# A change to a kernel

A Trainium2 kernel in raw Bass. Each change is traced through the code before it is run; then its result is given, and at the end why.

## The inputs

From the reference program:

~~~python
kernel_name = 'mk_decoder_preln_d1_seqx_r4_4a2bb2'
~~~

The reference program's inputs, by name, type and shape:

~~~text
x: float32 [16, 256, 256]
ctx_1024: float32 [16, 77, 256]
L0_attn_w_cq: float32 [256, 96]
L0_attn_g_qnorm: float32 [96]
L0_attn_w_dq_nope: float32 [96, 512]
L0_attn_w_dq_rope: float32 [96, 1024]
L0_attn_w_ckv: float32 [256, 32]
L0_attn_g_kvnorm: float32 [32]
L0_attn_w_dk_nope: float32 [32, 512]
L0_attn_w_dv: float32 [32, 512]
L0_attn_w_krope: float32 [256, 64]
L0_attn_w_imp: float32 [256, 1]
L0_attn_w_selk: float32 [256, 1536]
L0_attn_w_selv: float32 [256, 512]
L0_attn_w_wink: float32 [256, 1536]
L0_attn_w_winv: float32 [256, 512]
L0_attn_w_gate: float32 [256, 3]
L0_attn_w_proj: float32 [512, 256]
L0_xattn_Wq: float32 [256, 256]
L0_xattn_bq: float32 [256]
L0_xattn_Wk: float32 [256, 256]
L0_xattn_bk: float32 [256]
L0_xattn_Wv: float32 [256, 256]
L0_xattn_bv: float32 [256]
L0_xattn_Wo: float32 [256, 256]
L0_xattn_bo: float32 [256]
L0_ffn_w_gate: float32 [768, 256]
L0_ffn_w_up: float32 [768, 256]
L0_ffn_w_down: float32 [256, 768]
~~~

## The kernel

This version passes the check below. Parts that the changes do not touch are left out, as marked.

~~~python
from contextlib import ExitStack
import numpy as np
import concourse.bass as bass
from concourse import mybir
ALU = mybir.AluOpType
ACT = mybir.ActivationFunctionType
AX = mybir.AxisListType
F32 = mybir.dt.float32
BF16 = mybir.dt.bfloat16
P = 128
B, T, C = 16, 256, 256
TT, CT = T // P, C // P
HEADS, GROUP = 16, 4
GROUPS = HEADS // GROUP
PART = 32
# ... lines 16 to 18 left out
KEEP = 64
# ... lines 20 to 22 left out
XD = C // HEADS
XH = P // XD
INNER = 768
IT = INNER // P
# ... lines 27 to 43 left out
    def __init__(self, sem, per, first=0):
        self.sem, self.per, self.first = sem, per, first
    def wait(self, eng, b, k):
        assert k + self.first > 0
        eng.wait_ge(self.sem, b * self.per + k + self.first)
    def wait_all(self, eng, passes):
        eng.wait_ge(self.sem, passes * self.per + self.first)
def build(nc, io):
    with ExitStack() as outer:
        x1_dram = nc.dram_tensor("x1_scratch", (B, P, TT * C), F32, kind="Internal").ap()
        h_dram = nc.dram_tensor("h_scratch", (B, P, CT * T), F32, kind="Internal").ap()
        x2_dram = nc.dram_tensor("x2_scratch", (B, P, TT * C), F32, kind="Internal").ap()
        u_dram = nc.dram_tensor("u_scratch", (B, P, IT * T), F32, kind="Internal").ap()
        ident = outer.enter_context(nc.sbuf_tensor("ident", [P, P], F32))
        hmax = outer.enter_context(nc.sbuf_tensor("hmax", [P, 1], F32))
        self_attention(nc, io, x1_dram, ident, hmax)
        cross_attention(nc, io, x1_dram, h_dram, x2_dram, ident, hmax)
        feed_forward(nc, io, h_dram, x2_dram, u_dram, ident, hmax)
def self_attention(nc, io, x1_dram, ident, hmax):
    with ExitStack() as ctx:
        def sb(name, shape, dt=F32):
            return ctx.enter_context(nc.sbuf_tensor(name, shape, dt))
        def signal(name, per=1, first=0):
            return Signal(ctx.enter_context(nc.semaphore("s_" + name)), per, first)
        def prime(eng, *signals):
            for s in signals:
                eng.sem_inc(s.sem, s.first)
# ... lines 71 to 80 left out
        w_proj = sb("w_proj", [P, GROUPS, C])
# ... lines 82 to 86 left out
        before = sb("before", [P, TT, T])
# ... lines 88 to 91 left out
        xin = sb("xin", [P, TT, C])
        xres = sb("x_residual", [P, TT, C])
        stats = sb("stats", [P, TT, 6])
        meanvar = sb("meanvar", [P, TT, 2])
        vareps = sb("vareps", [P, TT])
        rstd = sb("rstd", [P, TT])
        xn = sb("xn", [P, TT, C])
        xnT = sb("xnT", [P, CT, T])
# ... lines 100 to 131 left out
        x1 = sb("x1", [P, TT, C])
        ps = ctx.enter_context(nc.psum_tensor("ps", [P, 8, 512], F32))
        flat = ps[:, 0:4, :].rearrange("p a b -> p (a b)")
        b4, b5, bO, bM = ps[:, 4, :], ps[:, 5, :], ps[:, 6, :], ps[:, 7, :]
        loads = [
# ... lines 137 to 141 left out
            (ident, "ident"),
# ... lines 143 to 151 left out
        s_xn = signal("ln_done", 2, first=1)
        s_xnT_ps = signal("xnT_ps", 1)
        s_xnT = signal("xnT", 1)
# ... lines 155 to 182 left out
        s_s = signal("scores", HEADS)
# ... lines 184 to 196 left out
        ahead = {
            4: ([], ["stats"]),
            6: ([], ["norm"]),
            8: (["xnT"], ["lat"]),
# ... lines 201 to 225 left out
        def bank_read(eng, b, step):
            if step == "xnT":
                s_xnT.wait(eng, b, 1)
# ... lines 229 to 255 left out
        def _(sp):
            prime(sp, *s_group, s_out)
            for tile, name in loads:
                src = io[name]
                dims = len(tile.shape)
                dst = tile[:, :] if dims == 2 else tile[:, :, :] if dims == 3 else tile[:, :, :, :]
                sp.dma_start(dst, src).then_inc(s_w.sem, 16)
# ... lines 263 to 272 left out
            def row(b, nxt):
                if nxt:
                    s_xn.wait(sp, b + 1, 0)
# ... lines 276 to 294 left out
        def _(pe):
            prime(pe, s_selT_ps)
            pe.wait_ge(s_w.sem, 16 * len(loads))
            pe.wait_ge(s_init.sem, 5)
            def normed_transposes(b):
                s_xn.wait(pe, b, 2)
                for i in range(TT):
                    for c in range(CT):
                        m = pe.transpose(halves[:, c, i * P:(i + 1) * P], xn[:, i, c * P:(c + 1) * P], ident[:, :])
                m.then_inc(s_xnT_ps.sem, 1)
            def latents(b):
                for i in range(TT):
                    for c in range(CT):
                        m = pe.matmul(bM[:, i * T:i * T + LC], xnT[:, c, i * P:(i + 1) * P], w_lat[:, c, :],
                                      start=(c == 0), stop=(c == CT - 1))
                m.then_inc(s_lat_ps.sem, 1)
            def importance(b):
                for c in range(CT):
                    m = pe.matmul(bM[:, 0:T], w_imp[:, c, :], xnT[:, c, :], start=(c == 0), stop=(c == CT - 1))
# ... lines 314 to 319 left out
            def latent_transposes(b):
                s_nlat.wait(pe, b, 4)
                for i in range(TT):
                    m = pe.transpose(bM[:, i * P:(i + 1) * P], nlat[:, i, :], ident[:, :])
                m.then_inc(s_nT_ps.sem, 1)
            def shared_key(b):
                for part in range(2):
                    for c in range(CT):
                        m = pe.matmul(halves[:, part, :], w_kr[:, c, part * P:(part + 1) * P],
                                      xnT[:, c, :], start=(c == 0), stop=(c == CT - 1))
# ... lines 330 to 336 left out
            def selected(b):
                s_pick.wait(pe, b, 2)
                for c in range(CT):
                    for i in range(TT):
                        m = pe.matmul(bM[:, c * KEEP:(c + 1) * KEEP], xn[:, i, c * P:(c + 1) * P],
                                      pick[:, i, :], start=(i == 0), stop=(i == TT - 1))
                m.then_inc(s_selT_ps.sem, 1)
            def head_values(b, k):
                i = k % 2
                if k < 2:
                    for c in range(CT):
                        m = pe.matmul(bM, xnT[:, c, i * P:(i + 1) * P], w_winv[:, c, :], start=(c == 0),
# ... lines 349 to 356 left out
            def task(b, g, n):
                col = lambda part: slice((g * PARTS + part) * P, (g * PARTS + part + 1) * P)
                if n == 0:
                    for part in (1, 2):
                        for c in range(CT):
                            m = pe.matmul(halves[:, part - 1, :], w_win[:, c, col(part)], xnT[:, c, :],
                                          start=(c == 0), stop=(c == CT - 1))
                elif n == 1:
                    pe.matmul(halves[:, 0, :], w_kn[:, g * P:(g + 1) * P], nT[:, :], start=True, stop=True)
                    for c in range(CT):
                        m = pe.matmul(halves[:, 1, :], w_win[:, c, col(0)], xnT[:, c, :],
# ... lines 368 to 378 left out
            makes = {"xnT": normed_transposes, "lat": latents, "srow": importance, "gate": gate_logits,
# ... lines 380 to 394 left out
            def scores(b, h):
# ... lines 396 to 419 left out
            def transposes(b, h):
# ... lines 421 to 427 left out
                for to, at in ((b4[:, 0:P], w0), (b4[:, P:2 * P], w1), (b4[:, 2 * P:3 * P], b0),
                               (b4[:, 3 * P:4 * P], b1), (b5[:, 0:P], w1 + P), (b5[:, P:2 * P], b1 + P)):
                    pe.transpose(to, p[:, at:at + P], ident[:, :])
                pe.transpose(b5[0:KEEP, 2 * P:3 * P], p[:, e0:e0 + KEEP], ident[:, :])
                pe.transpose(b5[0:KEEP, 3 * P:4 * P], p[:, e1:e1 + KEEP], ident[:, :]).then_inc(s_pt_ps.sem, 1)
# ... lines 433 to 448 left out
            def projection(b):
                s_o.wait(pe, b, GROUPS)
                for i in range(TT):
                    for g in range(GROUPS):
                        m = pe.matmul(bO[:, i * C:(i + 1) * C], OT[:, g, i * P:(i + 1) * P], w_proj[:, g, :],
                                      start=(g == 0), stop=(g == GROUPS - 1))
                m.then_inc(s_proj.sem, 1)
            def row(b, nxt):
                before = (b, (1, 3))
                for h in range(SLOTS):
                    before = make(steps(b, h, 0, nxt), before)
                    if h < HEADS:
                        scores(b, h)
# ... lines 462 to 472 left out
        def _(act):
            act.wait_ge(s_w.sem, 16 * len(loads))
            act.wait_ge(s_init.sem, 5)
            def copy(out, src, sig, scale=1.0):
                act.activation(out, src, ACT.Copy, scale=scale).then_inc(sig.sem, 1)
            def nope_copies(b, g, n):
                s_task_ps.wait(act, b, 4 * g + n + 1)
                gg = g % 2
                if n == 1:
                    s_group[gg].wait(act, b, GDMA * (g // 2))
                    act.activation(st[:, gg, 0, BC0:BC0 + T], halves[:, 0, :], ACT.Copy)
                    copy(st[:, gg, 0, WC0:WC0 + T], halves[:, 1, :], s_copy)
                if n == 3:
                    copy(st[:, gg, 0, QC:QC + T], halves[:, 0, :], s_copy, scale=DK ** -0.5)
                    copy(st[:, gg, 0, SC0:SC0 + KEEP], bM[:, T:T + KEEP], s_copy)
            def take(todo):
                for b, step in todo:
                    if step == "xnT":
                        s_xnT_ps.wait(act, b, 1)
                        copy(xnT[:, :, :].rearrange("p a b -> p (a b)"), bM, s_xnT)
                    elif step == "lat":
                        s_lat_ps.wait(act, b, 1)
                        copy(lat[:, :, :], halves[:, :, 0:LC], s_lat)
# ... lines 496 to 502 left out
                    elif step == "selT":
                        s_selT_ps.wait(act, b, 1)
                        copy(selT[:, :, :].rearrange("p a b -> p (a b)"), bM[:, 0:CT * KEEP], s_selT)
                    elif step in ("value0", "value1", "value2", "value3", "value4"):
                        k = int(step[5:])
                        s_v_ps.wait(act, b, k + 1)
                        rows = KEEP if k == 4 else P
                        copy(V[0:rows, k, :], bM[0:rows, :], s_v)
                    elif isinstance(step, tuple) and step[1] in (1, 3):
                        nope_copies(b, *step)
            def exps(b, h):
# ... lines 514 to 526 left out
            def evacuate(b, h):
                s_pt_ps.wait(act, b, h + 1)
                act.activation(PT[:, h % GROUP, 2 * T:3 * T], b5[:, 0:T], ACT.Copy)
                copy(PT[0:KEEP, h % GROUP, 3 * T:4 * T], b5[0:KEEP, T:2 * T], s_ptb)
            def row(b, nxt):
                for h in range(SLOTS):
                    take(steps(b, h, 0, nxt))
                    take(steps(b, h, 1, nxt))
                    if h < HEADS:
                        exps(b, h)
                    if values_due(h) is not None:
                        s_o_ps.wait(act, b, values_due(h) + 1)
                        copy(OT[:, values_due(h), :], bO[:, 0:T], s_o)
# ... lines 540 to 546 left out
        def _(pool):
            prime(pool, s_rot)
# ... lines 549 to 555 left out
            def inverse_root(b, k, out, src, n, ready, done):
                ready.wait(pool, b, k)
                pool.tensor_tensor(out, src, minus_half[:, 0:n], ALU.pow).then_inc(done.sem, 1)
# ... lines 559 to 562 left out
            def take(todo):
                for b, step in todo:
                    if step == "stats":
                        inverse_root(b, 1, rstd[:, :], vareps[:, :], TT, s_ve, s_rstd)
                    elif step == "ms":
                        inverse_root(b, 4, rlat[:, :, :].rearrange("p a b -> p (a b)"),
# ... lines 569 to 580 left out
            def scale(b, h):
                s_coef.wait(pool, b, h + 1)
                pool.tensor_tensor(held[:, 1 + h % 2:2 + h % 2], minus_half[:, 0:1], minus_half[:, 1:2], ALU.add)
                for i in (1, 0):
                    for a in (WIN, BASE, SEL):
# ... lines 586 to 588 left out
                        pool.tensor_scalar(p, p, coef[:, h % 2, c:c + 1], 1.0, ALU.mult, ALU.mult)\
# ... lines 590 to 601 left out
        def _(dve):
            prime(dve, s_x1, s_xn)
# ... lines 604 to 607 left out
            def statistics(b):
# ... lines 609 to 613 left out
                for i in range(TT):
                    dve.bn_aggr(meanvar[:, i, :], stats[:, i, :]).then_inc(s_mv.sem, 1)
                s_mv.wait(dve, b, 2)
                dve.tensor_scalar(vareps[:, :], meanvar[:, :, 1], LN_EPS, None, ALU.add).then_inc(s_ve.sem, 1)
            def norm(b):
                s_rstd.wait(dve, b, 1)
                s_selT_ps.wait(dve, b, 0)
                for i in range(TT):
                    dve.tensor_scalar(xn[:, i, :], xin[:, i, :], meanvar[:, i, 0:1], rstd[:, i:i + 1],
                                      ALU.subtract, ALU.mult).then_inc(s_xn.sem, 1)
            def mean_squares(b):
                s_lat.wait(dve, b, 1)
                s_rot.wait(dve, b, 0)
                for k, (i, n, a, z) in enumerate(latent_parts):
                    if k:
                        s_ms.wait(dve, b, k)
                    dve.tensor_tensor_reduce(sq[:, 0, 0:z - a], lat[:, i, a:z], lat[:, i, a:z],
                                             1.0 / (z - a), RMS_EPS, ALU.mult, ALU.add,
                                             ms[:, i, n:n + 1]).then_inc(s_ms.sem, 1)
            def normed_latents(b):
                s_rlat.wait(dve, b, 1)
                for i, n, a, z in latent_parts:
                    dve.tensor_scalar(nlat[:, i, a:z], lat[:, i, a:z], rlat[:, i, n:n + 1], None,
                                      ALU.mult).then_inc(s_nlat.sem, 1)
            def own_importance(b):
                s_srow.wait(dve, b, 1)
                for i in range(TT):
                    dve.tensor_tensor_reduce(junk[:, i, 0:P], srow[:, i * P:(i + 1) * P], ident[:, :], 1.0,
                                             0.0, ALU.mult, ALU.add, scol[:, i:i + 1]).then_inc(s_rankop.sem, 1)
            def ties(b):
# ... lines 644 to 647 left out
                for i in range(TT):
                    s_rankop.wait(dve, b, 3 + i)
                    dve.tensor_tensor_reduce(junk[:, i, :], junk[:, i, :], before[:, i, :], 1.0, 0.0,
                                             ALU.mult, ALU.add, tie[:, i:i + 1]).then_inc(s_rankop.sem, 1)
            def larger(b):
# ... lines 653 to 656 left out
                for i in range(TT):
                    s_rankop.wait(dve, b, 7 + i)
                    dve.tensor_reduce(cnt[:, i:i + 1], junk[:, i, :], AX.X, ALU.add)\
# ... lines 660 to 664 left out
            def pick_columns(b):
# ... lines 666 to 668 left out
                for i in range(TT):
                    dve.tensor_scalar(pick[:, i, :], iota64[:, :], rank[:, i:i + 1], chosen[:, i:i + 1],
                                      ALU.is_equal, ALU.mult).then_inc(s_pick.sem, 1)
            def products(b, k, src, table, width, scale=None):
# ... lines 673 to 676 left out
                dve.scalar_tensor_tensor(rot1[:, :, 0:width], src, one, cos, ALU.mult, ALU.mult)
                dve.scalar_tensor_tensor(rot2[:, 0, 0:width], src[:, 1, :], -one, sin, ALU.mult, ALU.mult)
                dve.scalar_tensor_tensor(rot2[:, 1, 0:width], src[:, 0, :], one, sin, ALU.mult, ALU.mult)\
# ... lines 680 to 690 left out
            takes = {"stats": statistics, "norm": norm, "ms": mean_squares, "nlat": normed_latents,
                     "scol": own_importance, "ties": ties, "larger": larger, "rank": pick_columns}
            def take(todo):
                for b, step in todo:
# ... lines 695 to 699 left out
                    elif step == "gate":
                        s_gate_ps.wait(dve, b, 1)
                        dve.tensor_reduce(gmax[:, :], bM[:, 0:3], AX.X, ALU.max, negate=True)\
                            .then_inc(s_gmax.sem, 1)
                    elif step == "gate_done":
# ... lines 705 to 707 left out
                        dve.tensor_scalar(gate[:, :], gexp[:, :], ginv[:, 0:1], None, ALU.mult)\
# ... lines 709 to 714 left out
            def maxima(b, h):
# ... lines 716 to 721 left out
                dve.tensor_reduce(m[:, 0:2], both(S1, T, T + KEEP), AX.X, ALU.max, negate=True)\
                    .then_inc(s_max.sem, 1)
                dve.tensor_reduce(m[:, 3:5], both(S0, P, P + KEEP), AX.X, ALU.max, negate=True)\
                    .then_inc(s_max.sem, 1)
                sel = S[:, S1 + T:S0 + P + KEEP].rearrange("p (a k) -> p a k", k=KEEP)
                dve.tensor_reduce(m[:, 2:6:3], sel[:, 0:8:7, :], AX.X, ALU.max, negate=True)\
                    .then_inc(s_max.sem, 1)
            def coefficients(b, h):
# ... lines 730 to 735 left out
                s_rinv.wait(dve, b, h + 1)
                dve.tensor_tensor(coef[:, h % 2, :].rearrange("p (a k) -> p a k", a=2),
                                  rinv[:, h % 2, :].rearrange("p (a k) -> p a k", a=2),
                                  gate[:, :].unsqueeze(1).to_broadcast([P, 2, 3]), ALU.mult)\
                    .then_inc(s_coef.sem, 1)
            def evacuate(b, h):
                s_pt_ps.wait(dve, b, h + 1)
                dve.tensor_copy(PT[:, h % GROUP, 0:2 * T], b4).then_inc(s_pta.sem, 1)
            def row(b, nxt):
                for h in range(SLOTS):
                    take(steps(b, h, 0, nxt))
                    if h < HEADS:
                        maxima(b, h)
                    take(steps(b, h, 1, nxt))
                    if 1 <= h <= HEADS:
                        coefficients(b, h - 1)
                    if LAG <= h < HEADS + LAG:
                        evacuate(b, h - LAG)
                s_proj.wait(dve, b, 1)
                s_xres.wait(dve, b, 16)
                s_out.wait(dve, b, 0)
                dve.tensor_tensor(x1[:, :, :].rearrange("p a b -> p (a b)"), bO,
                                  xres[:, :, :].rearrange("p a b -> p (a b)"), ALU.add).then_inc(s_x1.sem, 1)
            take([(0, s) for s in first_row])
            with dve.Fori(0, B - 1) as b:
                row(b, True)
            row(B - 1, False)
def cross_attention(nc, io, x1_dram, h_dram, x2_dram, ident, hmax):
    with ExitStack() as ctx:
        def sb(name, shape, dt=F32):
            return ctx.enter_context(nc.sbuf_tensor(name, shape, dt))
        def two(name, shape):
            return [sb(name + "_%d" % r, shape) for r in range(2)]
        def signals(name, per=1, first=0):
            return [Signal(ctx.enter_context(nc.semaphore("s_%s_%d" % (name, r))), per, first)
                    for r in range(2)]
        def prime(eng, *pairs):
            for pair in pairs:
                for s in pair:
                    eng.sem_inc(s.sem, s.first)
        w_x = sb("w_x", [P, 4, CT, C])
        own16 = sb("own16", [P, XH])
        xb = sb("xb", [P, 2, CT])
        xrow = sb("xrow", [P, 2, C])
        minus_half = sb("minus_half2", [P, TT])
        x1 = two("x1", [P, TT, C])
        x1b = two("x1b", [P, TT, C])
        ctxT = two("ctxT", [P, CT, CTX])
        stats = two("stats2", [P, 2, TT, 6])
        meanvar = two("meanvar2", [P, 2, TT, 2])
# ... lines 786 to 792 stand in the diff
        Vz = two("Vz", [CTX, HEADS // 2, 2, 2, XD])
        q2 = two("q2", [P, CT, T])
        nmax2 = two("nmax2", [P, HEADS])
        P2 = two("P2", [P, TT, HEADS, CTX])
        rs2 = two("rs2", [P, TT, HEADS])
        ri2 = two("ri2", [P, TT, HEADS])
        PT2 = two("PT2", [P, HEADS, T])
        O2T = two("O2T", [P, CT, T])
        x2 = two("x2", [P, TT, C])
        hT = two("hT", [P, CT, T])
        hm = two("hm", [P, 1])
        ps = ctx.enter_context(nc.psum_tensor("ps_x", [P, 8, 512], F32))
        bank = lambda r, n: ps[:, 4 * r + n, :]
        loads = [(w_x, "w_x"), (own16, "own16"), (xb, "xb"), (xrow, "xrow")]
        s_w = ctx.enter_context(nc.semaphore("s_x_weights"))
        s_init = ctx.enter_context(nc.semaphore("s_x_init"))
# ... lines 809 to 835 stand in the diff
        s_hmax = Signal(ctx.enter_context(nc.semaphore("s_h_running_max")), 2, first=1)
        s_out = signals("x_stored", 32, first=1)
        PAIRS = B // 2
        STAGES = 10
        def rows(eng, early, first, second):
            def period(old, new, nxt):
                for k in range(STAGES):
                    for row, stages in ((old, second), (new, first), (nxt, early)):
                        if row:
                            for step in stages.get(k, []):
                                step(*row)
            period(None, None, (0, 0))
            period(None, (0, 0), (0, 1))
            with eng.Fori(0, PAIRS - 1) as b:
                period((b, 0), (b, 1), (b + 1, 0))
                period((b, 1), (b + 1, 0), (b + 1, 1))
            period((PAIRS - 1, 0), (PAIRS - 1, 1), None)
            period((PAIRS - 1, 1), None, None)
        def tile(step, i):
            return lambda b, r: step(b, r, i)
        block = ctx.enter_context(nc.Block())
        @block.sync
        def _(sp):
            prime(sp, s_out)
            for tile, name in loads:
                dims = len(tile.shape)
                dst = tile[:, :] if dims == 2 else tile[:, :, :] if dims == 3 else tile[:, :, :, :]
                sp.dma_start(dst, io[name]).then_inc(s_w, 16)
            def load(b, r):
                s_x1b[r].wait(sp, b, 0)
# ... lines 866 to 879 stand in the diff
                load(0, r)
            with sp.Fori(0, PAIRS - 1) as b:
                for r in range(2):
                    load(b + 1, r)
                    store(b, r)
            for r in range(2):
                store(PAIRS - 1, r)
            for r in range(2):
# ... lines 888 to 894 stand in the diff
                s_t2[r].wait(pe, b, 0)
                for f in range(CT):
# ... lines 897 to 920 stand in the diff
                        m = pe.matmul(bank(r, 3)[:, f * T:(f + 1) * T], w_x[:, 0, c, f * P:(f + 1) * P],
                                      xnT[r][:, c, :], start=(c == 0), stop=(c == CT - 1))
# ... lines 923 to 933 stand in the diff
                                      Kbd[r][:, f, 4 * n:4 * n + 4, :].rearrange("p a b -> p (a b)"),
                                      start=True, stop=True)
# ... lines 936 to 942 stand in the diff
                        s_t2[r].wait(pe, b, k - 1)
                    for m4 in range(4):
                        m = pe.transpose(bank(r, n % 2)[0:CTX, m4 * P:(m4 + 1) * P],
                                         P2[r][:, i, 4 * n + m4, :], ident[:, :])
                    m.then_inc(s_t2_ps[r].sem, 1)
            def values(b, r):
                s_t2[r].wait(pe, b, 8)
                for w in range(2):
                    for pair in range(HEADS // 2):
                        j, f = pair % 4, pair // 4
                        m = pe.matmul(bank(r, 2)[32 * j:32 * (j + 1), f * T:(f + 1) * T],
                                      Vz[r][:, pair, w, :, :].rearrange("p a b -> p (a b)"),
                                      PT2[r][0:CTX, 2 * pair + w, :], start=(w == 0 and f == 0), stop=(w == 1),
                                      skip_group_check=True)
                m.then_inc(s_o2_ps[r].sem, 1)
            def output(b, r):
                s_o2[r].wait(pe, b, 1)
                for i in range(TT):
                    for f in range(CT):
# ... lines 962 to 983 stand in the diff
                for n in range(4):
                    s_t2_ps[r].wait(act, b, 4 * i + n + 1)
                    copy(PT2[r][0:CTX, 4 * n:4 * n + 4, i * P:(i + 1) * P],
                         bank(r, n % 2)[0:CTX, :].rearrange("p (h t) -> p h t", h=4), s_t2[r])
# ... lines 988 to 995 stand in the diff
            prime(pool, s_x1b)
            for r in range(2):
                pool.memset(Vz[r][:, :, :, :, :], 0.0).then_inc(s_init, 1)
            pool.memset(minus_half[:, :], -0.5).then_inc(s_init, 1)
            pool.wait_ge(s_w, 16 * len(loads))
            pool.wait_ge(s_init, 3)
            def inverse_root(b, r, k):
                s_ln[k][r].wait(pool, b, 5)
                pool.tensor_tensor(rstd[r][:, k, :], vareps[r][:, k, :], minus_half[:, :], ALU.pow)\
                    .then_inc(s_rstd[k][r].sem, 1)
# ... lines 1006 to 1017 stand in the diff
                m.then_inc(s_kbd[r].sem, 1)
            def normalise(b, r, i):
                s_r2[r].wait(pool, b, 2 * i + 2)
# ... lines 1021 to 1027 stand in the diff
        def _(dve):
            prime(dve, s_x2)
            dve.sem_inc(s_hmax.sem, s_hmax.first)
            dve.wait_ge(s_w, 16 * len(loads))
            dve.wait_ge(s_init, 3)
            def statistics(b, r, k):
                src = (x2 if k else x1)[r]
                (s_x2 if k else s_in)[r].wait(dve, b, 1 if k else 32)
                for i in range(TT):
                    dve.bn_stats(stats[r][:, k, i, :], src[:, i, :]).then_inc(s_ln[k][r].sem, 1)
                s_ln[k][r].wait(dve, b, 2)
                dve.tensor_copy(held[r][:, 0:1], stats[r][:, k, 0, 0:1])
                for i in range(TT):
                    dve.bn_aggr(meanvar[r][:, k, i, :], stats[r][:, k, i, :]).then_inc(s_ln[k][r].sem, 1)
                s_ln[k][r].wait(dve, b, 4)
                dve.tensor_scalar(vareps[r][:, k, :], meanvar[r][:, k, :, 1], LN_EPS, None, ALU.add)\
                    .then_inc(s_ln[k][r].sem, 1)
# ... lines 1045 to 1070 stand in the diff
                    m = dve.tensor_scalar(q2[r][:, f, :], bank(r, 3)[:, f * T:(f + 1) * T], xb[:, 0, f:f + 1],
                                          XD ** -0.5, ALU.add, ALU.mult)
                m.then_inc(s_q2[r].sem, 1)
            def shift(b, r, i):
# ... lines 1075 to 1082 stand in the diff
            def sums(b, r, i):
                s_e2[r].wait(dve, b, i + 1)
                dve.tensor_reduce(rs2[r][:, i, :], P2[r][:, i, :, :], AX.X, ALU.add).then_inc(s_r2[r].sem, 1)
                s_r2[r].wait(dve, b, 2 * i + 1)
                dve.reciprocal(ri2[r][:, i, :], rs2[r][:, i, :]).then_inc(s_r2[r].sem, 1)
            def residual(b, r):
                s_y2_ps[r].wait(dve, b, 1)
                s_x1b[r].wait(dve, b, 1)
                s_out[r].wait(dve, b, 0)
                dve.tensor_tensor(x2[r][:, :, :].rearrange("p a b -> p (a b)"), bank(r, 3),
# ... lines 1093 to 1106 stand in the diff
    with ExitStack() as ctx:
        def sb(name, shape, dt=F32):
            return ctx.enter_context(nc.sbuf_tensor(name, shape, dt))
        def signal(name, per=1, first=0):
            return Signal(ctx.enter_context(nc.semaphore("s_" + name)), per, first)
        def prime(eng, *signals):
            for s in signals:
                eng.sem_inc(s.sem, s.first)
        NB = INNER * C // P // BLK
        WC = INNER * C // P
        G = sb("G", [P, B, IT * T])
        wT = [sb("wgT", [P, CT, INNER]), sb("wuT", [P, CT, INNER]), sb("wdT", [P, IT, C])]
        wn = sb("wn", [P, WC])
        wq = sb("wq", [P, WC])
        wmax = sb("wmax", [P, NB])
        wscale = sb("wscale", [P, NB])
        winv = sb("winv", [P, NB])
        hin = sb("hin", [P, 2, CT * T])
        hq = sb("hq", [P, 2, CT * T])
        ubuf = sb("ubuf", [P, 2, IT * T])
        t1 = sb("t1", [P, IT * T])
        t2 = sb("t2", [P, IT * T])
        t3 = sb("t3", [P, IT * T])
        am = sb("am", [P, IT, 2])
        amc = sb("amc", [P, 2])
        held = sb("held3", [P, 1])
        run = sb("run", [P, 4])
        tot = sb("tot", [P, 5])
        sc = sb("sc", [P, 5])
        raw = sb("raw", [P, 5])
        inv = sb("inv", [P, 5])
        tmp = sb("tmp", [P, 5])
        xres = sb("xres", [P, 2, TT * C])
        yout = sb("yout", [P, 2, TT * C])
        ps = ctx.enter_context(nc.psum_tensor("ps2", [P, 8, 512], F32))
        GATE, UP, PROD, OUTQ, INP = range(5)
        s_wn = signal("w_loaded", 0)
        s_wop = signal("w_ops", 0)
        s_wt_ps = signal("wT_ps", 0)
        s_wt = signal("wT", 0)
        s_tot = signal("total_max", 0)
        s_sc = signal("scale_ops", 0)
        s_zero = signal("zeroed", 0)
        s_h = signal("h_loaded", 32)
        s_hr = signal("h_raised", 2, first=1)
        s_hq = signal("h_quantised", 2, first=1)
        s_gu_ps = signal("gu_ps", 2 * IT, first=1)
        s_gu = signal("gu_copied", 2 * IT, first=1)
        s_gum = signal("gu_max", 2 * IT, first=1)
        s_amc = signal("a_block_max", 2)
# ... lines 1157 to 1185 left out
        def _(sp):
            prime(sp, s_ust, s_yst)
# ... lines 1188 to 1229 left out
        def _(pe):
            prime(pe, s_gu_ps, s_y_ps)
            for n in range(3):
                pe.wait_ge(s_wop.sem, 8 * (n + 1))
                rows, cols = ((IT, CT), (IT, CT), (CT, IT))[n]
                w = wq[:, :].rearrange("p (r c) -> p r c", r=rows)
                order = [(r, c) for c in range(cols) for r in range(rows)]
                for k, (r, c) in enumerate(order):
# ... lines 1238 to 1240 left out
                    m = pe.transpose(ps[:, (q // 4) % 2, (q % 4) * P:(q % 4 + 1) * P],
                                     w[:, r, c * P:(c + 1) * P], ident[:, :])
# ... lines 1243 to 1262 left out
            with pe.Fori(0, B // 2) as bb:
                for k in range(2):
                    s_oq.wait(pe, bb, k + 1)
                    for i in range(TT):
# ... lines 1267 to 1269 left out
                        for it in range(IT):
                            m = pe.matmul(ps[:, n, 0:C], (t2, t3)[k][:, it * T + i * P:it * T + (i + 1) * P],
                                          wT[2][:, it, :], start=(it == 0), stop=(it == IT - 1))
                        m.then_inc(s_y_ps.sem, 1)
        def raised(act, out, src, stage, sig):
            act.activation(out, src, ACT.Copy, scale=inv[:, stage:stage + 1], bias=MAGIC).then_inc(sig.sem, 1)
        @block.scalar
        def _(act):
            prime(act, s_gu, s_hr, s_ur)
# ... lines 1279 to 1319 left out
        def _(dve):
            prime(dve, s_gp, s_gum, s_hq, s_op, s_y)
            for n in range(3):
# ... lines 1323 to 1329 left out
                op(dve.tensor_reduce(wmax[:, :], wb, AX.X, ALU.max, apply_absolute_value=True))
                dve.wait_ge(s_wop.sem, k + 1)
                op(dve.tensor_scalar(wscale[:, :], wmax[:, :], 1.0 / 7.0, 1e-12, ALU.mult, ALU.max))
# ... lines 1333 to 1336 left out
                op(dve.tensor_tensor(qb, wb, bc(winv), ALU.mult))
# ... lines 1338 to 1340 left out
                op(dve.tensor_scalar(wq[:, :], wq[:, :], MAGIC, 7.0, ALU.subtract, ALU.min))
# ... lines 1342 to 1344 left out
                op(dve.tensor_tensor(qb, qb, bc(wscale), ALU.mult))
            def scales(first, stage, unit):
# ... lines 1347 to 1349 left out
                if unit is None:
                    dve.tensor_scalar(m, t, 1.0, None, ALU.mult).then_inc(s_sc.sem, 1)
                else:
                    dve.tensor_scalar(m, t, unit, None, ALU.mult).then_inc(s_sc.sem, 1)
                dve.wait_ge(s_sc.sem, n + 1)
                dve.tensor_scalar(s, m, 1.0 / QMAX, 1e-12, ALU.mult, ALU.max).then_inc(s_sc.sem, 1)
# ... lines 1356 to 1358 left out
                if unit is None:
                    dve.tensor_scalar(v, v, 1.0, None, ALU.mult).then_inc(s_sc.sem, 1)
                else:
                    dve.tensor_scalar(v, v, unit, None, ALU.mult).then_inc(s_sc.sem, 1)
# ... lines 1363 to 1367 left out
            with dve.Fori(0, B // 2) as bb:
                for k in range(2):
                    s_hr.wait(dve, bb, k + 1)
                    s_gu_ps.wait(dve, bb, 0)
                    dve.tensor_scalar(hq[:, k, :], t1[:, k * CT * T:(k + 1) * CT * T], MAGIC, QMAX,
                                      ALU.subtract, ALU.min).then_inc(s_hq.sem, 1)
                for k in range(2):
                    if k:
                        s_amc.wait(dve, bb, k)
                    for it in range(IT):
# ... lines 1378 to 1380 left out
                        dve.tensor_reduce(am[:, it, :], ps[:, n_ % 6, :].rearrange("p (a t) -> p a t", a=2),
                                          AX.X, ALU.max, apply_absolute_value=True).then_inc(s_gum.sem, 1)
                    s_gum.wait(dve, bb, (k + 1) * IT)
                    dve.tensor_reduce(amc[:, :], am[:, :, :].rearrange("p i a -> p a i"), AX.X, ALU.max)\
# ... lines 1385 to 1392 left out
            with dve.Fori(0, B) as c:
                s_gr.wait(dve, c, 1)
                dve.tensor_scalar(t1[:, :], t1[:, :], MAGIC, QMAX, ALU.subtract, ALU.min).then_inc(s_gq.sem, 1)
                s_sr.wait(dve, c, 1)
                dve.tensor_scalar(t2[:, :], t2[:, :], MAGIC, 65535.0, ALU.subtract, ALU.min)\
                    .then_inc(s_sqz.sem, 1)
                s_sqz.wait(dve, c, 1)
                dve.tensor_tensor(at_block(c), t1[:, :], t2[:, :], ALU.mult).then_inc(s_gp.sem, 1)
                s_gp.wait(dve, c, 1)
                dve.tensor_copy(held[:, :], run[:, 0:1])
                dve.tensor_reduce(amc[:, 0:1], at_block(c), AX.X, ALU.max, apply_absolute_value=True)\
# ... lines 1404 to 1409 left out
            dve.tensor_scalar(raw[:, PROD:PROD + 1], sc[:, GATE:GATE + 1], 1.0 / 65536.0, None, ALU.mult)\
# ... lines 1411 to 1414 left out
            dve.tensor_scalar(raw[:, OUTQ:OUTQ + 1], sc[:, PROD:PROD + 1], sc[:, UP:UP + 1], None, ALU.mult)\
                .then_inc(s_sc.sem, 1)
            with dve.Fori(0, B) as c:
                s_ur.wait(dve, c, 1)
                dve.tensor_scalar(t1[:, :], t1[:, :], MAGIC, QMAX, ALU.subtract, ALU.min).then_inc(s_uq.sem, 1)
                s_pr.wait(dve, c, 1)
                dve.tensor_scalar(t2[:, :], t2[:, :], MAGIC, QMAX, ALU.subtract, ALU.min).then_inc(s_pq.sem, 1)
                s_uq.wait(dve, c, 1)
                s_pq.wait(dve, c, 1)
                dve.tensor_tensor(at_block(c), t1[:, :], t2[:, :], ALU.mult).then_inc(s_op.sem, 1)
                s_op.wait(dve, c, 1)
                dve.tensor_copy(held[:, :], run[:, 0:1])
                dve.tensor_reduce(amc[:, 0:1], at_block(c), AX.X, ALU.max, apply_absolute_value=True)\
# ... lines 1428 to 1436 left out
            dve.tensor_scalar(tmp[:, 0:2], sc[:, 0:2], 1.0, None, ALU.mult).then_inc(s_sc.sem, 1)
            dve.tensor_scalar(tmp[:, 2:4], sc[:, 0:2], 1.0, None, ALU.mult).then_inc(s_sc.sem, 1)
            with dve.Fori(0, B // 2) as bb:
                for k in range(2):
                    s_or.wait(dve, bb, k + 1)
                    t = (t2, t3)[k]
                    dve.tensor_scalar(t[:, :], t[:, :], MAGIC, QMAX, ALU.subtract, ALU.min)\
# ... lines 1444 to 1446 left out
                for k in range(2):
                    for i in range(TT):
                        s_y_ps.wait(dve, bb, 2 * k + i + 1)
                        dve.scalar_tensor_tensor(yout[:, k, i * C:(i + 1) * C], ps[:, 2 * k + i, 0:C],
                                                 sc[:, OUTQ:OUTQ + 1], xres[:, k, i * C:(i + 1) * C],
                                                 ALU.mult, ALU.add).then_inc(s_y.sem, 1)
def _layouts(i):
    f = np.float32
    def rows(w):
        return w.reshape(w.shape[0] // P, P, -1).transpose(1, 0, 2)
# ... lines 1457 to 1462 left out
        both = np.concatenate([nope.reshape(n, HEADS, 1, PART), rope.reshape(n, HEADS, 2, PART)], axis=2)
# ... lines 1464 to 1479 left out
    return {
        "x": a["x"],
        "ctxT": a["ctx_1024"].transpose(0, 2, 1),
        "w_lat": rows(np.concatenate([att("w_cq"), att("w_ckv"), att("w_gate")[:, GATE_ORDER]], axis=1)),
        "w_imp": rows(np.tile(att("w_imp"), (1, P))),
        "w_win": rows(split(att("w_wink"))),
        "w_sel": rows(split(att("w_selk"))),
        "w_winv": rows(att("w_winv")),
        "w_selv": rows(att("w_selv")),
# ... lines 1489 to 1491 left out
        "w_kr": rows(np.concatenate([np.tile(kr[:, :PART], (1, GROUP)), np.tile(kr[:, PART:], (1, GROUP))], 1)),
        "w_proj": rows(att("w_proj")),
        "w_x": np.stack([rows(xat(n).T) for n in ("Wq", "Wk", "Wv", "Wo")], axis=1),
# ... lines 1495 to 1506 left out
        "ident": np.eye(P, dtype=f),
        "ffn_gate": rows(a["L0_ffn_w_gate"]).reshape(P, -1),
        "ffn_up": rows(a["L0_ffn_w_up"]).reshape(P, -1),
        "ffn_down": rows(a["L0_ffn_w_down"]).reshape(P, -1),
    }
def kernel(**inputs):
# ... lines 1513 to 1516 left out
    io = {k[3:]: nc.dram_tensor(k, v.shape, mybir.dt.from_np(v.dtype), kind="ExternalInput").ap()
          for k, v in arrays.items()}
    io["out"] = nc.dram_tensor("out", (B, T, C), F32, kind="ExternalOutput").ap()
# ... lines 1520 to 1522 left out
~~~

## The check

Each version is built for the chip and then run in the instruction-level simulator with its race detector on. The run must end, and the outputs must be finite and agree with the reference within bounds. A version can fail by a data race, a semaphore race, a deadlock, NaN or inf, wrong values, a read of memory that it has not written, or a refusal by the build. The simulator fills memory that was never written with NaN and refuses most reads of bytes that still belong to an earlier tile.

## Change 1, to the kernel above

~~~diff
--- before.py
+++ after.py
@@ -786,7 +786,7 @@
         vareps = two("vareps2", [P, 2, TT])
         rstd = two("rstd2", [P, 2, TT])
         held = two("held2", [P, 1])
-        xn = two("xn2", [P, TT, C])
+        xn = two("xn2", [P, 2, TT, C])
         xnT = two("xnT2", [P, CT, T])
         kT2 = two("kT2", [P, CT, CTX])
         Kbd = two("Kbd", [P, CT, XH, CTX])
@@ -809,27 +809,24 @@
         s_in = signals("x1_loaded", 32)
         s_ln = [signals("x_ln_ops_1", 5), signals("x_ln_ops_2", 5)]
         s_rstd = [signals("x_rstd_1", 1), signals("x_rstd_2", 1)]
-        s_xn = signals("x_normed", 4)
+        s_xn = [signals("x_normed_1", 2), signals("x_normed_2", 2)]
         s_x1b = signals("x1_biased", 1, first=1)
-        s_k2_ps = signals("xk_ps", 1)
-        s_v2_ps = signals("xv_ps", 1, first=1)
-        s_k2 = signals("xk", 1)
+        s_kv_ps = signals("xkv_ps", 2, first=1)
+        s_kv = signals("xkv", 2)
         s_kbd = signals("xk_blocks", 1)
-        s_v2 = signals("xv", 1)
-        s_xnT_ps = signals("xT_ps", 2, first=1)
-        s_xnT = signals("xT", 2, first=1)
+        s_xnT_ps = [signals("xT_ps_1", 1, first=1), signals("xT_ps_2", 1, first=1)]
+        s_xnT = [signals("xT_1", 1), signals("xT_2", 1)]
         s_q2_ps = signals("xq_ps", 1)
         s_q2 = signals("xq", 1)
         s_s2 = signals("xscores", 2)
-        s_m2 = signals("xmax", 2)
-        s_sub2 = signals("xshifted", 2)
+        s_sub2 = signals("xshifted", 4)
         s_e2 = signals("xexp", 2)
         s_r2 = signals("xsum", 4)
         s_n2 = signals("xprobs", 2)
         s_t2_ps = signals("xprobsT_ps", 8)
         s_t2 = signals("xprobsT", 8, first=1)
         s_o2_ps = signals("xheads_ps", 1)
-        s_o2 = signals("xheads_out", 1)
+        s_o2 = signals("xheads_out", 1, first=1)
         s_y2_ps = signals("xproj_ps", 1)
         s_x2 = signals("x2", 1, first=1)
         s_hm = signals("h_max", 1)
@@ -866,14 +863,14 @@
                 sp.dma_start(x1[r][:, :, :].rearrange("p a b -> p (a b)"),
                              x1_dram[bass.ds(2 * b + r, 1)].rearrange("o p c -> p (o c)"))\
                     .then_inc(s_in[r].sem, 16)
-                s_v2_ps[r].wait(sp, b, 0)
+                s_kv_ps[r].wait(sp, b, 0)
                 sp.dma_start(ctxT[r][:, :, :], io["ctxT"][bass.ds(2 * b + r, 1)].rearrange(
                     "o (i p) c -> p (o i) c", p=P)).then_inc(s_in[r].sem, 16)
             def store(b, r):
                 s_x2[r].wait(sp, b, 1)
                 sp.dma_start(x2_dram[bass.ds(2 * b + r, 1)].rearrange("o p c -> p (o c)"),
                              x2[r][:, :, :].rearrange("p a b -> p (a b)")).then_inc(s_out[r].sem, 16)
-                s_xnT[r].wait(sp, b, 2)
+                s_xnT[1][r].wait(sp, b, 1)
                 sp.dma_start(h_dram[bass.ds(2 * b + r, 1)].rearrange("o p c -> p (o c)"),
                              hT[r][:, :, :].rearrange("p a b -> p (a b)")).then_inc(s_out[r].sem, 16)
             for r in range(2):
@@ -888,7 +885,7 @@
                 s_out[r].wait_all(sp, PAIRS)
         @block.tensor
         def _(pe):
-            prime(pe, s_v2_ps, s_xnT_ps)
+            prime(pe, s_kv_ps, *s_xnT_ps)
             pe.wait_ge(s_w, 16 * len(loads))
             def context(b, r):
                 s_in[r].wait(pe, b, 32)
@@ -897,24 +894,22 @@
                     for c in range(CT):
                         m = pe.matmul(bank(r, 0)[:, f * P:f * P + CTX], w_x[:, 1, c, f * P:(f + 1) * P],
                                       ctxT[r][:, c, :], start=(c == 0), stop=(c == CT - 1))
-                m.then_inc(s_k2_ps[r].sem, 1)
+                m.then_inc(s_kv_ps[r].sem, 1)
                 for c in range(CT):
                     m = pe.matmul(bank(r, 1)[0:CTX, 0:C], ctxT[r][:, c, :], w_x[:, 2, c, :],
                                   start=(c == 0), stop=(c == CT - 1))
-                m.then_inc(s_v2_ps[r].sem, 1)
+                m.then_inc(s_kv_ps[r].sem, 1)
             def transposes(b, r, k):
-                s_xn[r].wait(pe, b, 2 * k + 2)
-                if k:
-                    s_o2[r].wait(pe, b, 1)
-                else:
-                    s_xnT[r].wait(pe, b, 0)
+                s_xn[k][r].wait(pe, b, 2)
+                if k == 0:
+                    s_o2[r].wait(pe, b, 0)
                 for i in range(TT):
                     for c in range(CT):
                         m = pe.transpose(bank(r, 2)[:, c * T + i * P:c * T + (i + 1) * P],
-                                         xn[r][:, i, c * P:(c + 1) * P], ident[:, :])
-                m.then_inc(s_xnT_ps[r].sem, 1)
+                                         xn[r][:, k, i, c * P:(c + 1) * P], ident[:, :])
+                m.then_inc(s_xnT_ps[k][r].sem, 1)
             def queries(b, r):
-                s_xnT[r].wait(pe, b, 1)
+                s_xnT[0][r].wait(pe, b, 1)
                 s_x2[r].wait(pe, b, 0)
                 for f in range(CT):
                     for c in range(CT):
@@ -923,11 +918,11 @@
                 m.then_inc(s_q2_ps[r].sem, 1)
             def scores(b, r, i):
                 if i:
-                    s_sub2[r].wait(pe, b, i)
+                    s_sub2[r].wait(pe, b, 2 * i)
                 else:
                     s_q2[r].wait(pe, b, 1)
                     s_kbd[r].wait(pe, b, 1)
-                    s_v2[r].wait(pe, b, 1)
+                    s_kv[r].wait(pe, b, 2)
                 for f in range(CT):
                     for n in range(2):
                         m = pe.matmul(bank(r, 2 * f + n)[:, 0:4 * CTX], q2[r][:, f, i * P:(i + 1) * P],
@@ -936,7 +931,7 @@
                 m.then_inc(s_s2[r].sem, 1)
             def probs_transposes(b, r, i):
                 s_n2[r].wait(pe, b, i + 1)
-                s_sub2[r].wait(pe, b, 2)
+                s_sub2[r].wait(pe, b, 4)
                 for n in range(4):
                     k = 4 * i + n
                     if k >= 2:
@@ -962,22 +957,22 @@
                         m = pe.matmul(bank(r, 3)[:, i * C:(i + 1) * C], O2T[r][:, f, i * P:(i + 1) * P],
                                       w_x[:, 3, f, :], start=(f == 0), stop=(f == CT - 1))
                 m.then_inc(s_y2_ps[r].sem, 1)
-            rows(pe, {8: [context]},
-                 {0: [tile(transposes, 0)], 1: [queries], 2: [tile(scores, 0)], 4: [tile(scores, 1)]},
+            rows(pe, {6: [context], 7: [tile(transposes, 0)], 8: [queries]},
+                 {0: [tile(scores, 0)], 4: [tile(scores, 1)]},
                  {3: [tile(probs_transposes, 0)], 5: [tile(probs_transposes, 1)], 6: [values], 7: [output],
                   9: [tile(transposes, 1)]})
         @block.scalar
         def _(act):
-            prime(act, s_xnT, s_t2)
+            prime(act, s_t2, s_o2)
             def copy(out, src, sig):
                 act.activation(out, src, ACT.Copy).then_inc(sig.sem, 1)
             def normed(b, r, k):
-                s_xnT_ps[r].wait(act, b, k + 1)
+                s_xnT_ps[k][r].wait(act, b, 1)
                 if k:
                     s_out[r].wait(act, b, 0)
-                copy((hT if k else xnT)[r][:, :, :].rearrange("p a b -> p (a b)"), bank(r, 2), s_xnT[r])
+                copy((hT if k else xnT)[r][:, :, :].rearrange("p a b -> p (a b)"), bank(r, 2), s_xnT[k][r])
             def exps(b, r, i):
-                s_sub2[r].wait(act, b, i + 1)
+                s_sub2[r].wait(act, b, 2 * i + 2)
                 p = P2[r][:, i, :, :].rearrange("p h k -> p (h k)")
                 act.activation(p, p, ACT.Exp).then_inc(s_e2[r].sem, 1)
             def evacuate(b, r, i):
@@ -988,8 +983,8 @@
             def heads_out(b, r):
                 s_o2_ps[r].wait(act, b, 1)
                 copy(O2T[r][:, :, :].rearrange("p a b -> p (a b)"), bank(r, 2), s_o2[r])
-            rows(act, {},
-                 {0: [tile(normed, 0)], 3: [tile(exps, 0)], 5: [tile(exps, 1)]},
+            rows(act, {7: [tile(normed, 0)]},
+                 {3: [tile(exps, 0)], 5: [tile(exps, 1)]},
                  {3: [tile(evacuate, 0)], 5: [tile(evacuate, 1)], 6: [heads_out], 9: [tile(normed, 1)]})
         @block.gpsimd
         def _(pool):
@@ -1006,12 +1001,12 @@
             def biased(b, r):
                 s_in[r].wait(pool, b, 32)
                 s_x2[r].wait(pool, b, 0)
-                s_xn[r].wait(pool, b, 2)
+                s_xn[0][r].wait(pool, b, 2)
                 pool.tensor_tensor(x1b[r][:, :, :], x1[r][:, :, :],
                                    xrow[:, 1:2, :].to_broadcast([P, TT, C]), ALU.add)\
                     .then_inc(s_x1b[r].sem, 1)
             def blocks(b, r):
-                s_k2[r].wait(pool, b, 1)
+                s_kv[r].wait(pool, b, 1)
                 for f in range(CT):
                     m = pool.tensor_tensor(Kbd[r][:, f, :, :], kT2[r][:, f:f + 1, :].to_broadcast([P, XH, CTX]),
                                            own16[:, :].unsqueeze(2).to_broadcast([P, XH, CTX]), ALU.mult)
@@ -1021,7 +1016,7 @@
                 pool.tensor_tensor(P2[r][:, i, :, :], P2[r][:, i, :, :],
                                    ri2[r][:, i, :].unsqueeze(2).to_broadcast([P, HEADS, CTX]), ALU.mult)\
                     .then_inc(s_n2[r].sem, 1)
-            rows(pool, {4: [tile(inverse_root, 0)], 8: [blocks]},
+            rows(pool, {4: [tile(inverse_root, 0)], 6: [blocks]},
                  {3: [biased]},
                  {1: [tile(normalise, 0)], 2: [tile(normalise, 1)], 7: [tile(inverse_root, 1)]})
         @block.vector
@@ -1045,26 +1040,23 @@
             def norm(b, r, k):
                 src = (x2 if k else x1)[r]
                 s_rstd[k][r].wait(dve, b, 1)
-                if k:
-                    s_xnT_ps[r].wait(dve, b, 1)
-                else:
-                    s_xnT_ps[r].wait(dve, b, 0)
-                for i in range(TT):
-                    dve.tensor_scalar(xn[r][:, i, :], src[:, i, :], meanvar[r][:, k, i, 0:1], rstd[r][:, k, i:i + 1],
-                                      ALU.subtract, ALU.mult).then_inc(s_xn[r].sem, 1)
+                s_xnT_ps[k][r].wait(dve, b, 0)
+                for i in range(TT):
+                    dve.tensor_scalar(xn[r][:, k, i, :], src[:, i, :], meanvar[r][:, k, i, 0:1], rstd[r][:, k, i:i + 1],
+                                      ALU.subtract, ALU.mult).then_inc(s_xn[k][r].sem, 1)
             def context(b, r):
-                s_k2_ps[r].wait(dve, b, 1)
+                s_kv_ps[r].wait(dve, b, 1)
                 for f in range(CT):
                     m = dve.tensor_scalar(kT2[r][:, f, :], bank(r, 0)[:, f * P:f * P + CTX], xb[:, 1, f:f + 1],
                                           None, ALU.add)
-                m.then_inc(s_k2[r].sem, 1)
-                s_v2_ps[r].wait(dve, b, 1)
+                m.then_inc(s_kv[r].sem, 1)
+                s_kv_ps[r].wait(dve, b, 2)
                 for w in range(2):
                     m = dve.tensor_tensor(
                         Vz[r][:, :, w, w, :],
                         bank(r, 1)[0:CTX, 0:C].rearrange("p (a w d) -> p a w d", w=2, d=XD)[:, :, w, :],
                         xrow[0:CTX, 0, :].rearrange("p (a w d) -> p a w d", w=2, d=XD)[:, :, w, :], ALU.add)
-                m.then_inc(s_v2[r].sem, 1)
+                m.then_inc(s_kv[r].sem, 1)
             def queries(b, r):
                 s_q2_ps[r].wait(dve, b, 1)
                 for f in range(CT):
@@ -1075,8 +1067,8 @@
                 s_s2[r].wait(dve, b, i + 1)
                 S = ps[:, 4 * r:4 * r + 4, 0:4 * CTX].rearrange("p f (h k) -> p f h k", k=CTX)
                 dve.tensor_reduce(nmax2[r][:, :].rearrange("p (f h) -> p f h", f=4), S, AX.X, ALU.max,
-                                  negate=True).then_inc(s_m2[r].sem, 1)
-                s_m2[r].wait(dve, b, i + 1)
+                                  negate=True).then_inc(s_sub2[r].sem, 1)
+                s_sub2[r].wait(dve, b, 2 * i + 1)
                 dve.tensor_tensor(P2[r][:, i, :, :].rearrange("p (f h) k -> p f h k", f=4), S,
                                   nmax2[r][:, :].rearrange("p (f h) -> p f h", f=4).unsqueeze(3)
                                   .to_broadcast([P, 4, 4, CTX]), ALU.add).then_inc(s_sub2[r].sem, 1)
@@ -1093,14 +1085,14 @@
                                   x1b[r][:, :, :].rearrange("p a b -> p (a b)"), ALU.add)\
                     .then_inc(s_x2[r].sem, 1)
             def largest(b, r):
-                s_xn[r].wait(dve, b, 4)
-                dve.tensor_reduce(hm[r][:, :], xn[r][:, :, :].rearrange("p a b -> p (a b)"), AX.X, ALU.max,
+                s_xn[1][r].wait(dve, b, 2)
+                dve.tensor_reduce(hm[r][:, :], xn[r][:, 1, :, :].rearrange("p a b -> p (a b)"), AX.X, ALU.max,
                                   apply_absolute_value=True).then_inc(s_hm[r].sem, 1)
                 s_hm[r].wait(dve, b, 1)
                 s_hmax.wait(dve, b, r)
                 dve.tensor_tensor(hmax[:, :], hmax[:, :], hm[r][:, :], ALU.max).then_inc(s_hmax.sem, 1)
-            rows(dve, {4: [tile(statistics, 0)], 8: [context]},
-                 {0: [tile(norm, 0)], 1: [queries], 3: [tile(shift, 0)], 5: [tile(shift, 1)]},
+            rows(dve, {4: [tile(statistics, 0)], 6: [tile(norm, 0), context], 8: [queries]},
+                 {3: [tile(shift, 0)], 5: [tile(shift, 1)]},
                  {1: [tile(sums, 0)], 2: [tile(sums, 1)], 7: [residual, tile(statistics, 1)],
                   9: [tile(norm, 1), largest]})
 def feed_forward(nc, io, h_dram, x2_dram, u_dram, ident, hmax):
~~~

### Trace

1. Hunks in order.
 - `xn2` gains an index k: `[P, 2, TT, C]`.
 - `s_xn`, `s_xnT_ps` and `s_xnT` split by k; `s_kv_ps` and `s_kv` merge the key and value signals; `s_sub2` absorbs `s_m2`, 4 per row; `s_o2` gets first=1.
 - SP: `load` waits `s_kv_ps`; `store` waits `s_xnT[1]`.
 - PE: primes and the increments of `context` change; `transposes`, `queries`, `scores` and `probs_transposes` change waits. The schedule moves context to 6, transposes 0 to 7 and queries to 8 in early.
 - ACT: primes, `normed`, `exps`; normed 0 moves to early 7.
 - Pool: `biased` and `blocks` change waits; blocks moves to early 6.
 - DVE: `norm`, `context`, `shift`, `largest` change; norm 0 and context move to early 6, queries to early 8.

2. Which rows share banks. `period((b, 0), (b, 1), (b + 1, 0))` gives old and nxt the same r, so stages of `second` and `early` share banks 4r to 4r+3. Within a stage, old runs first, then new, then nxt. PE order for r=0 in the first loop trip is therefore: probs 0 at 3 (banks 0, 1), probs 1 at 5, values at 6 (bank 2), context of (1,0) at 6 (banks 0, 1), output at 7 (bank 3), transposes 0 of (1,0) at 7 (bank 2), queries of (1,0) at 8 (bank 3), transposes 1 of (0,0) at 9 (bank 2). The next period makes (1,0) new, so `scores` 0 of (1,0) follows at stage 0, on banks 0 to 3.

3. Does early context overwrite banks 0 and 1 too soon? It sits after `values`, which waits `s_t2[r].wait(pe, b, 8)`, that is, all eight ACT evacuations of that row. Those banks are free.

4. Bank 2 at transposes 0 of (1,0): `s_o2[r].wait(pe, b, 0)` is 1*1+0+1 = 2, the priming plus the heads_out of (0,0). For b=0 it is 1, met by ACT's prime. ACT has read bank 2 before that value, so this closes.

5. Bank 3: queries of (1,0) waits `s_x2` at 1+0+1 = 2, which is the residual of (0,0) having read bank 3. That holds. `output` waits `s_o2` at b+2, posted by heads_out of its own row.

6. Bank 2 at transposes 1 of (0,0): normed 0 of (1,0) must have read it. PE's `queries` at stage 8 waited `s_xnT[0][r].wait(pe, b, 1)` = 2 for b=1, so ACT's copy is complete. `s_xn[1]` at 2 supplies the input. This closes as well.

7. Bank 2 at `scores` 0 of (1,0). Who reads the result of transposes 1 of (0,0)? ACT `normed` with k=1 at stage 9: `copy((hT if k else xnT)..., bank(r, 2), s_xnT[k][r])`. The scores write `bank(r, 2 * f + n)[:, 0:4 * CTX]`, where f=1, n=0 is bank 2. Is there a wait between them on PE? For i=0 the waits are `s_q2[r].wait(pe, b, 1)`, `s_kbd[r].wait(pe, b, 1)`, `s_kv[r].wait(pe, b, 2)`.
 - `s_q2`: DVE queries of (1,0) at stage 8, before norm 1 of (0,0) at stage 9 on DVE. It implies nothing of normed 1.
 - `s_kbd`: Pool blocks at stage 6.
 - `s_kv`: DVE context at stage 6.
 None follows `s_xnT[1]`. PE has no other step between stage 9 and the next stage 0, for either row set: `second` has nothing at 0, and `early` has nothing before 6.

8. Did the old code have a wait here? The old transposes 0 used `s_xnT[r].wait(pe, b, 0)`, with 2 per row and first=1: for b=1 that is 3, meaning both copies of row (0,0). It came at stage 0, before scores. The diff replaces it with `s_o2`, and the only readers of `s_xnT[1]` now are SP's `store`. The order of ACT's read before the scores' write is gone.

9. Could queue timing save it? The scores' waits are all satisfied before transposes 1 finishes, so the matmuls start right behind it on PE while ACT's copy of the 512 columns begins from `s_xnT_ps[1]`. The first two scores matmuls per tile (f=0) go to banks 0 and 1 and the third goes to bank 2. The PSUM page of the Trainium skill says a TensorE write and a ScalarE read of one bank and quadrant at once raise `PSUM_COLLISION`, and that engines need a semaphore by bank. Nothing here provides one. The same holds for r=1 one period later, and for every trip of the loop; it first occurs for (0,0) and (1,0).

10. Other checks, for an earlier failure.
 - Deadlock: DVE at 6 needs `s_rstd[0]` (Pool 4, fed by DVE 4) and `s_kv_ps` (PE 6). PE 6 needs ACT 5, which needs DVE 5 and PE 5. PE 7 needs ACT 6 and DVE 6. ACT 7 needs PE 7, PE 8 needs ACT 7 and DVE 7, and DVE 8 needs PE 8. Pool 7 needs DVE 7, and DVE 9 needs Pool 7. Every wait points backwards in stage order, so no cycle.
 - In the first period (None, None, (0,0)) the primes give `s_x2`=1, `s_o2`=1, `s_kv_ps`=1, each matching k=0.
 - `s_kv`: both increments come from DVE in order; Pool's 2b+1 is the key half, PE's 2b+2 the value half.
 - `s_sub2`: shift 0 posts 1 and 2, shift 1 posts 3 and 4; waits 1, 2, 3, 4 fit.
 - `xn[r][:, k]` is guarded by `s_xnT_ps[k]` at b+1, the transposes of the previous row with the same k. `largest` reads k=1 on DVE itself, and its wait on `s_hm` orders that read before the next norm 1.
 - `selected` and other users in self_attention are separate.
 - Space grows by 2 tiles of 2048 bytes per partition, 4 KiB; the total cannot be formed from the printed lines.

11. Weighing. The unordered pair of step 7 stands on every trip of the loop: ACT's read of bank 2 in normed 1 against PE's write of bank 2 in the next row's scores 0. No cycle, count error or uncovered read was found that would be met earlier. The race detector should report a PSUM race in cross attention.

Verdict before the run: it fails with a data race (chance of passing: 4 in 100).

### Result

The version failed with a data race.

~~~text
PsumBankConflict: PSUM bank conflict (core 0): Activation READ(ps_x) and the earlier PE WRITE(ps_x) both use PSUM bank 2, partitions 0-31, and nothing orders them: the earlier instruction is PE instruction #7173 and engine Activation is only synchronized with PE instructions through #7170.
Prior Instruction I-3690 :  PE Matmult out=[dt.float32@ps_x_set+1024:[[4096, 128], [1, 308]]] in=[dt.float32@Kbd_0_set+616:[[1232, 128], [1, 308]], dt.float32@q2_0_set+256:[[512, 128], [1, 128]]] start_tensor_calc=True stop_tensor_calc=True tile_size=(128, 128) tile_position=(0, 0) 
Current Instruction I-4021 : ACT Activation wait:S[s_x_stored_0]>=R[Activation_tmp_4018] out=[dt.float32@hT_0_set:[[512, 128], [1, 512]]] in=[dt.float32@ps_x_set+1024:[[4096, 128], [1, 512]], 0, 1, 0] func=ActivationFunctionType.Copy  update:S[s_xT_2_0]++1
~~~

## Trying a fix

Step 7 found this: I-4021 is `normed` with k=1, reading bank 2 and raising `s_xT_2_0`; I-3690, PE #7173, is `scores` 0 on `Kbd_0`. Activation is synchronized only through #7170. PE needs the previous row's `s_xnT[1]` before `scores`, hence a primed count.

~~~diff
--- before.py
+++ after.py
@@ -816,5 +816,5 @@
         s_kbd = signals("xk_blocks", 1)
         s_xnT_ps = [signals("xT_ps_1", 1, first=1), signals("xT_ps_2", 1, first=1)]
-        s_xnT = [signals("xT_1", 1), signals("xT_2", 1)]
+        s_xnT = [signals("xT_1", 1), signals("xT_2", 1, first=1)]
         s_q2_ps = signals("xq_ps", 1)
         s_q2 = signals("xq", 1)
@@ -924,4 +924,5 @@
                     s_kbd[r].wait(pe, b, 1)
                     s_kv[r].wait(pe, b, 2)
+                    s_xnT[1][r].wait(pe, b, 0)
                 for f in range(CT):
                     for n in range(2):
@@ -964,5 +965,5 @@
         @block.scalar
         def _(act):
-            prime(act, s_t2, s_o2)
+            prime(act, s_t2, s_o2, s_xnT[1])
             def copy(out, src, sig):
                 act.activation(out, src, ACT.Copy).then_inc(sig.sem, 1)
~~~

For b=0 the new wait is for 1, the ACT prime; for b=1 it is for 2, the hT copy of the previous row with the same r. That copy sits at stage 9 and `scores` 0 at the next stage 0, so the wait points backwards and closes no cycle. SP's store wait rises by one with `first`, matching the prime. All increments come from ACT in order. A second fault hidden by the first remains possible, but the other bank and buffer reuses appear ordered. Chance of passing: 90 in 100.

The patched version passed the check.

The pass confirms that the primed wait orders the `hT` copy before `scores` 0 in the simulator; the patched version was not run on a chip. The patch cures the fault and keeps the early schedule and the split signals. It gives up one small overlap: the f=0 matmuls, on banks 0 and 1, now also wait for the copy, though a wait placed before f=1 would cover bank 2. The forecast's counts agree with the printed lines.

## Why change 1 failed

The rule comes from the Trainium skill's PSUM page: a TensorE write and a ScalarE read of one bank and quadrant at once raise `PSUM_COLLISION` and spoil the read, so a semaphore has to order them. Before the change, `s_xnT[r].wait(pe, b, 0)` in the k=0 branch of `transposes` protected these lines. On a chip the copy could be spoiled whenever the two overlap, and `hT` would take scores if the write came first (not run).

The trace in hindsight. Steps 7 and 8 decided it: they named the pair, the waits that do not cover it and the lost wait.

Step 10 says "Every wait points backwards in stage order", which is false. Several waits stay inside a stage, as its own list shows: DVE 6 on PE 6, ACT 7 on PE 7, DVE 8 on PE 8. The same-stage chains still form no cycle.

The patched version keeps the schedule and the tiles and adds one wait with its primed count, so the open doubts on deadlock and space are settled for the simulator.

To carry over. When a change moves a step to an earlier stage or splits a semaphore by phase, list for each PSUM bank the last accesses by each engine before the next access by another engine to the same quadrants, and find the wait, direct or through other engines, that still orders each such pair. Include waits lost from a step that used to run first.
